# A change to a kernel

A Trainium2 kernel in Tile for eight cores. Each change is traced through the code before it is run; then its result is given, and at the end why.

## The inputs

From the reference program:

~~~python
kernel_name = 'mk_flamingo_gated_d1_seqx_r4_f548e4'
~~~

The reference program's inputs, by name, type and shape, before any split over the cores:

~~~text
x: bfloat16 [8, 256, 1024]
ctx_4096: bfloat16 [8, 256, 1024]
g_xattn: bfloat16 [1]
g_ffn: bfloat16 [1]
L0_xattn_Wt: bfloat16 [256, 256]
L0_xattn_Wp: bfloat16 [256, 256]
L0_xattn_Wg: bfloat16 [256, 256]
L0_xattn_Wz: bfloat16 [256, 32]
L0_xattn_gn_w: bfloat16 [256]
L0_xattn_gn_b: bfloat16 [256]
L0_ffn_W_base: bfloat16 [1024, 1024]
L0_ffn_b_base: bfloat16 [1024]
L0_ffn_W_router: bfloat16 [8, 1024]
L0_ffn_A_stack: bfloat16 [8, 16, 1024]
L0_ffn_B_stack: bfloat16 [8, 1024, 16]
~~~

## The kernel

This version passes the check below.

~~~python
import concourse.bass as bass
from concourse import mybir
from concourse.masks import make_identity
from concourse.libnrt import PhysicalAddress, logical_to_physical_core_id, get_dma_mask_from_physical
F32 = mybir.dt.float32
BF = mybir.dt.bfloat16
ALU = mybir.AluOpType
ACT = mybir.ActivationFunctionType
EPS = 1e-5
AXES = ("core_a", "core_b", "hbm")
def input_shard_spec():
    return {
        "x": (AXES, None, None),
        "ctx_4096": (AXES, None, None),
        "L0_ffn_W_base": (None, AXES),
        "L0_ffn_W_router": (None, AXES),
        "L0_ffn_A_stack": (None, None, AXES),
        "L0_ffn_B_stack": (None, AXES, None),
    }
def _route(arm):
    rank = arm.logical % 8
    base = arm.logical - rank
    tgt = logical_to_physical_core_id(base, 0, trn_type="TRN2")
    pa = PhysicalAddress.from_phys(tgt, node_id=0)
    masks = {
        r: get_dma_mask_from_physical(logical_to_physical_core_id(base + r, 0, trn_type="TRN2"), tgt)
        for r in range(1, 8)
    }
    return rank, pa, masks, sum(bin(m).count("1") for m in masks.values())
def kernel(tc, ins, outs):
    nc = tc.nc
    out = outs[0]
    V, S, G, T = nc.vector, nc.scalar, nc.gpsimd, nc.tensor
    E = mybir.EngineType
    with (
        tc.sbuf_pool(name="sb", bufs=1) as sb,
        tc.sbuf_pool(name="junk", bufs=2) as jk,
        tc.psum_pool(name="pZ", bufs=1) as ps_z,
        tc.psum_pool(name="pG", bufs=2) as ps_g,
        tc.psum_pool(name="pP", bufs=2) as ps_p,
        tc.psum_pool(name="pC", bufs=2) as ps_c,
        tc.manual_schedule(engines={E.PE, E.DVE, E.Activation, E.Pool, E.SP}),
    ):
        def tile(shape, dt, name):
            return sb.tile(shape, dt, name=name)
        x = [tile([128, 1024], BF, f"x{h}") for h in range(2)]
        c = [tile([128, 1024], BF, f"c{h}") for h in range(2)]
        wp = tile([128, 2, 256], BF, "wp")
        wg = tile([128, 2, 256], BF, "wg")
        wt = tile([128, 2, 256], BF, "wt")
        wz = tile([128, 2, 32], BF, "wz")
        wn = [tile([128, 4, 128], BF, f"wn{n}") for n in range(2)]
        an = tile([128, 128], BF, "an")
        rn = tile([8, 128], BF, "rn")
        bn = tile([128, 8, 16], BF, "bn")
        gg = tile([128, 2], BF, "gg")
        gnw = tile([128, 2], BF, "gnw")
        gnb = tile([128, 2], BF, "gnb")
        bbr = tile([1, 1024], BF, "bbr")
        wnv = ins["L0_ffn_W_base"].rearrange("(n b p) d -> n p b d", n=2, p=128)
        nc.sync.dma_start(out=x[0][:], in_=ins["x"][0, 0:128, :])
        nc.scalar.dma_start(out=gg[:, 0:1], in_=ins["g_xattn"][None, :].to_broadcast([128, 1]))
        nc.scalar.dma_start(out=gg[:, 1:2], in_=ins["g_ffn"][None, :].to_broadcast([128, 1]))
        nc.sync.dma_start(out=x[1][:], in_=ins["x"][0, 128:256, :])
        nc.scalar.dma_start(out=wz[:], in_=ins["L0_xattn_Wz"].rearrange("(h p) c -> p h c", p=128))
        nc.scalar.dma_start(out=bbr[:], in_=ins["L0_ffn_b_base"][None, :])
        nc.sync.dma_start(out=wp[:], in_=ins["L0_xattn_Wp"].rearrange("(h p) c -> p h c", p=128))
        nc.sync.dma_start(out=wg[:], in_=ins["L0_xattn_Wg"].rearrange("(h p) c -> p h c", p=128))
        nc.sync.dma_start(out=c[0][:], in_=ins["ctx_4096"][0, 0:128, :])
        nc.sync.dma_start(out=wt[:], in_=ins["L0_xattn_Wt"].rearrange("(h p) c -> p h c", p=128))
        nc.sync.dma_start(out=c[1][:], in_=ins["ctx_4096"][0, 128:256, :])
        nc.sync.dma_start(out=wn[0][:], in_=wnv[0])
        nc.sync.dma_start(out=an[:], in_=ins["L0_ffn_A_stack"].rearrange("e r d -> (e r) d"))
        nc.sync.dma_start(out=rn[:], in_=ins["L0_ffn_W_router"][:, :])
        nc.sync.dma_start(out=wn[1][:], in_=wnv[1])
        nc.sync.dma_start(out=bn[:], in_=ins["L0_ffn_B_stack"].rearrange("e p r -> p e r"))
        da = tile([128, 1], F32, "da")
        V.memset(da[:], 0.0)
        dz = tile([128, 512], BF, "dz")
        V.memset(dz[:], 0.0)
        S.activation(da[:], da[:], ACT.Exp)
        ident = tile([128, 128], BF, "ident")
        make_identity(nc, ident[:])
        G.dma_start(out=gnw[:], in_=ins["L0_xattn_gn_w"].rearrange("(h p) -> p h", p=128), allow_slow_non_contiguous=True)
        G.dma_start(out=gnb[:], in_=ins["L0_xattn_gn_b"].rearrange("(h p) -> p h", p=128), allow_slow_non_contiguous=True)
        ones = tile([128, 128], F32, "ones")
        onesn = tile([128, 128], F32, "onesn")
        V.memset(ones[:], 0.0)
        for g in range(4):
            V.memset(ones[32 * g:32 * g + 32, 32 * g:32 * g + 32], 1.0)
        V.tensor_scalar(onesn[:], ones[:], 1.0 / 32768, None, op0=ALU.mult)
        m8 = [tile([128, 8], F32, f"m8_{h}") for h in range(2)]
        for h in range(2):
            V.memset(m8[h][:], 3.0e38)
        mhalf = tile([128, 1], F32, "mhalf")
        V.memset(mhalf[:], -0.5)
        epsc = tile([128, 1], F32, "epsc")
        V.memset(epsc[:], EPS)
        onesr = tile([1, 128], BF, "onesr")
        V.memset(onesr[:], 1.0)
        zp, gp, pp, po, ph = {}, {}, {}, {}, {}
        def hsl(h):
            return slice(h * 128, (h + 1) * 128)
        def nsl(n):
            return slice(n * 512, (n + 1) * 512)
        def warm(dst, n):
            for _ in range(n):
                T.matmul(dst, lhsT=dz[:, 0:128], rhs=dz[:], start=True, stop=True)
        gp[0, 0] = ps_g.tile([128, 512], F32, name="pg")
        gp[0, 1] = ps_g.tile([128, 512], F32, name="pg")
        warm(gp[0, 0][:], 5)
        thb = tile([128, 1024], BF, "thb")
        th = tile([128, 2], F32, "th")
        th32 = tile([128, 1], F32, "th32")
        S.activation(th[:], gg[:], ACT.Tanh)
        for n in range(2):
            pbb = ps_c.tile([128, 512], F32, name="pt")
            T.matmul(pbb[:], lhsT=onesr[:], rhs=bbr[:, nsl(n)], start=True, stop=True)
            S.activation(thb[:, nsl(n)], pbb[:], ACT.Copy, scale=th[:, 1:2])
        warm(gp[0, 0][:], 2)
        stx = [tile([128, 2, 6], F32, f"stx{h}") for h in range(2)]
        mv = [tile([128, 2], F32, f"mv{h}") for h in range(2)]
        rs = [tile([128, 1], F32, f"rs{h}") for h in range(2)]
        mhl = [tile([128, 2], BF, f"mhl{h}") for h in range(2)]
        wpT = [tile([128, 256], BF, f"wpT{h}") for h in range(2)]
        wgT = tile([128, 2, 256], BF, "wgT")
        wph = [tile([128, 256], BF, f"wph{j}") for j in range(2)]
        wpl = [tile([128, 256], BF, f"wpl{j}") for j in range(2)]
        wzT = tile([128, 2, 32], BF, "wzT")
        bd = tile([128, 2, 128], BF, "bd")
        wztT = tile([128, 2, 256], BF, "wztT")
        gw = tile([128, 2], F32, "gw")
        gb = tile([128, 2], F32, "gb")
        def rsqrt_x(h):
            G.tensor_tensor(rs[h][:], rs[h][:], mhalf[:], op=ALU.pow)
        def transpose_w(w, pt):
            for j in range(2):
                for h in range(2):
                    T.transpose(pt[:, j, h * 128:(h + 1) * 128], w[:, h, j * 128:(j + 1) * 128], ident[:])
        V.transpose(wzT[:], wz[:])
        for h in range(2):
            V.tensor_tensor(
                bd[:, h, :].rearrange("p (g o) -> p g o", g=4),
                wzT[:, h:h + 1, :].to_broadcast([128, 4, 32]),
                ones[:].rearrange("p (g o) -> p g o", g=4), op=ALU.mult)
        V.tensor_scalar(th32[:], th[:, 1:2], 32.0, None, op0=ALU.mult)
        V.bn_stats(stx[0][:, 0, :], x[0][:, nsl(0)])
        V.bn_stats(stx[0][:, 1, :], x[0][:, nsl(1)])
        V.bn_stats(stx[1][:, 0, :], x[1][:, nsl(0)])
        V.bn_aggr(mv[0][:], stx[0][:])
        V.bn_stats(stx[1][:, 1, :], x[1][:, nsl(1)])
        V.tensor_scalar(rs[0][:], mv[0][:, 1:2], EPS, None, op0=ALU.add)
        rsqrt_x(0)
        V.bn_aggr(mv[1][:], stx[1][:])
        V.tensor_copy(mhl[0][:, 0:1], mv[0][:, 0:1])
        V.tensor_scalar(rs[1][:], mv[1][:, 1:2], EPS, None, op0=ALU.add)
        rsqrt_x(1)
        G.tensor_scalar(gw[:], gnw[:], th[:, 0:1], None, op0=ALU.mult)
        G.tensor_scalar(gb[:], gnb[:], th[:, 0:1], None, op0=ALU.mult)
        pt = ps_c.tile([128, 2, 256], BF, name="pt")
        transpose_w(wp, pt)
        for j in range(2):
            S.copy(wpT[j][:], pt[:, j, :])
        pt = ps_c.tile([128, 2, 256], BF, name="pt")
        transpose_w(wg, pt)
        S.activation(wph[0][:], wpT[0][:], ACT.Copy, scale=rs[0][:])
        S.copy(wgT[:], pt[:])
        V.tensor_copy(mhl[1][:, 0:1], mv[1][:, 0:1])
        V.scalar_tensor_tensor(wpl[0][:], wpT[0][:], rs[0][:], wph[0][:], op0=ALU.mult, op1=ALU.subtract)
        for h in range(2):
            V.tensor_tensor(mhl[h][:, 1:2], mv[h][:, 0:1], mhl[h][:, 0:1], op=ALU.subtract)
        V.tensor_scalar(wph[1][:], wpT[1][:], rs[1][:], None, op0=ALU.mult)
        V.scalar_tensor_tensor(wpl[1][:], wpT[1][:], rs[1][:], wph[1][:], op0=ALU.mult, op1=ALU.subtract)
        warm(gp[0, 0][:], 4)
        pt = ps_c.tile([128, 2, 256], F32, name="pt")
        for j in range(2):
            for h in range(2):
                T.matmul(pt[:, j, h * 128:(h + 1) * 128], lhsT=wt[:, h, j * 128:(j + 1) * 128], rhs=bd[:, h, :], start=True, stop=True)
        rec = [[tile([128, 8, 512], BF, f"rec{h}{n}") for n in range(2)] for h in range(2)]
        payA = tile([128, 648], BF, "payA")
        payB = tile([128, 640], BF, "payB")
        RA = tile([128, 8, 648], BF, "RA")
        RB = tile([128, 8, 640], BF, "RB")
        xr = [tile([128, 1024], BF, f"xr{h}") for h in range(2)]
        z = [tile([128, 1024], BF, f"z{h}") for h in range(2)]
        xrs = [tile([128, 1], F32, f"xrs{h}") for h in range(2)]
        sta = [[tile([128, 1], F32, f"sta{h}{n}") for n in range(2)] for h in range(2)]
        stz = [tile([128, 2], F32, f"stz{h}") for h in range(2)]
        gs = [[tile([128, 512], F32, f"gs{h}{n}") for n in range(2)] for h in range(2)]
        u = [[tile([128, 512], BF, f"u{h}{n}") for n in range(2)] for h in range(2)]
        x2c = [[tile([128, 512], BF, f"x2c{h}{n}") for n in range(2)] for h in range(2)]
        x2f = [[tile([128, 512], BF, f"x2f{h}{n}") for n in range(2)] for h in range(2)]
        x2T = [[tile([128, 4, 128], BF, f"x2T{h}{n}") for n in range(2)] for h in range(2)]
        r2 = [tile([128, 1], F32, f"r2_{h}") for h in range(2)]
        r2t = [tile([128, 1], F32, f"r2t_{h}") for h in range(2)]
        hT = [tile([128, 128], BF, f"hT{h}") for h in range(2)]
        pm = tile([128, 2], F32, "pm")
        names = "muez nvar nmzr nmxr k1 k2 t e rg agw s bias mean2".split()
        sm = [{k: tile([128, 2 if k == "muez" else 1], F32, f"{k}{h}") for k in names} for h in range(2)]
        def mm_g(h, n):
            if (h, n) not in gp:
                gp[h, n] = ps_g.tile([128, 512], F32, name="pg")
            for j in range(2):
                T.matmul(gp[h, n][:], lhsT=wgT[:, j, hsl(h)], rhs=c[j][:, nsl(n)], start=j == 0, stop=j == 1)
            S.copy(gs[h][n][:], gp[h, n][:])
        def mm_z(h):
            zp[h] = ps_z.tile([128, 1024], F32, name="pz")
            for n in range(2):
                for j in range(2):
                    T.matmul(zp[h][:, nsl(n)], lhsT=wztT[:, j, hsl(h)], rhs=c[j][:, nsl(n)], start=j == 0, stop=j == 1)
        def z_copy(h):
            S.activation(z[h][:], zp[h][:], ACT.Identity, accum_out=stz[h][:, 0:1])
        def z_square(h):
            jz = jk.tile([128, 1024], BF, name="jz")
            S.activation(jz[:], zp[h][:], ACT.Square, accum_out=stz[h][:, 1:2])
        def mm_pm():
            pmp = ps_c.tile([128, 2], F32, name="pt")
            for h in range(2):
                seq = [(w, j, i) for j in range(2) for w in (wph, wpl) for i in range(2)]
                for k, (w, j, i) in enumerate(seq):
                    T.matmul(pmp[:, h:h + 1], lhsT=w[j][:, hsl(h)], rhs=mhl[j][:, i:i + 1], start=k == 0, stop=k == 7)
            V.tensor_copy(pm[:], pmp[:])
        def mm_p(h, n, part=range(4)):
            if 0 in part:
                pp[h, n] = ps_p.tile([128, 512], F32, name="pp")
            for i, (w, j) in enumerate((w, j) for j in range(2) for w in (wph, wpl)):
                if i in part:
                    T.matmul(pp[h, n][:], lhsT=w[j][:, hsl(h)], rhs=x[j][:, nsl(n)], start=i == 0, stop=i == 3)
        def att_row(h, n):
            jp = jk.tile([128, 512], BF, name="jp")
            V.scalar_tensor_tensor(jp[:], pp[h, n][:], pm[:, h:h + 1], gs[h][n][:], op0=ALU.subtract, op1=ALU.mult, accum_out=sta[h][n][:])
        def residual(h):
            V.scalar_tensor_tensor(xr[h][:], c[h][:], th[:, 0:1], x[h][:], op0=ALU.mult, op1=ALU.add, accum_out=xrs[h][:])
        def z_group(h):
            m = sm[h]
            gz = ps_c.tile([128, 2], F32, name="pt")
            T.matmul(gz[:], lhsT=onesn[:], rhs=stz[h][:], start=True, stop=True)
            V.tensor_copy(m["muez"][:], gz[:])
            V.tensor_scalar(m["nmzr"][:], stz[h][:, 0:1], -1.0 / 1024, None, op0=ALU.mult)
            V.scalar_tensor_tensor(m["nvar"][:], m["muez"][:, 0:1], m["muez"][:, 0:1], m["muez"][:, 1:2], op0=ALU.mult, op1=ALU.subtract)
        def center(h):
            V.tensor_scalar(sm[h]["nmxr"][:], xrs[h][:], -1.0 / 1024, None, op0=ALU.mult)
        ga = {}
        def att_sum(h):
            ga[h] = ps_p.tile([128, 1], F32, name="pp")
            for n in range(2):
                T.matmul(ga[h][:], lhsT=ones[:], rhs=sta[h][n][:], start=n == 0, stop=n == 1)
        def att_group(h):
            m = sm[h]
            V.tensor_scalar(m["t"][:], ga[h][:], m["nvar"][:], -1.0, op0=ALU.mult, op1=ALU.mult)
            V.scalar_tensor_tensor(m["e"][:], ga[h][:], m["t"][:], epsc[:], op0=ALU.mult, op1=ALU.add)
            G.tensor_tensor(m["rg"][:], m["e"][:], mhalf[:], op=ALU.pow)
            V.tensor_tensor(m["agw"][:], ga[h][:], gw[:, h:h + 1], op=ALU.mult)
            V.scalar_tensor_tensor(m["k1"][:], m["nmzr"][:], -1.0, m["muez"][:, 0:1], op0=ALU.mult, op1=ALU.subtract)
            V.tensor_tensor(m["k2"][:], gb[:, h:h + 1], m["nmxr"][:], op=ALU.subtract)
        ss = [[tile([128, 1], F32, f"ss{h}{n}") for n in range(2)] for h in range(2)]
        def scale_shift(h):
            m = sm[h]
            V.tensor_tensor(m["s"][:], m["agw"][:], m["rg"][:], op=ALU.mult)
            V.scalar_tensor_tensor(m["bias"][:], m["s"][:], m["nmzr"][:], m["nmxr"][:], op0=ALU.mult, op1=ALU.add)
            for n in range(2):
                V.tensor_scalar(u[h][n][:], z[h][:, nsl(n)], m["s"][:], m["bias"][:], op0=ALU.mult, op1=ALU.add)
            for n in range(2):
                V.tensor_tensor(x2c[h][n][:], u[h][n][:], xr[h][:, nsl(n)], op=ALU.add)
            V.scalar_tensor_tensor(m["mean2"][:], m["s"][:], m["k1"][:], m["k2"][:], op0=ALU.mult, op1=ALU.add)
        def x2_transpose(h, n):
            px = ps_c.tile([128, 512], BF, name="pt")
            for k in range(4):
                T.transpose(px[:, k * 128:(k + 1) * 128], x2c[h][n][:, k * 128:(k + 1) * 128], ident[:])
            V.tensor_copy(x2T[h][n][:].rearrange("p k t -> p (k t)"), px[:])
        def norm2_sum(h):
            for n in range(2):
                jq = jk.tile([128, 512], BF, name="jq")
                S.activation(jq[:], x2c[h][n][:], ACT.Square, accum_out=ss[h][n][:])
        def norm2(h):
            G.tensor_scalar(ss[h][0][:], ss[h][0][:], ss[h][1][:], 1024 * EPS, op0=ALU.add, op1=ALU.add)
            G.tensor_tensor(r2[h][:], ss[h][0][:], mhalf[:], op=ALU.pow)
            G.tensor_tensor(r2t[h][:], r2[h][:], th32[:], op=ALU.mult)
        def add_back(h, n):
            V.scalar_tensor_tensor(x2f[h][n][:], x2c[h][n][:], sm[h]["mean2"][:], thb[:, nsl(n)], op0=ALU.add, op1=ALU.add)
        def mm_router(h):
            ph[h] = ps_c.tile([128, 136], F32, name="pt")
            for k in range(8):
                T.matmul(ph[h][:], lhsT=x2T[h][k // 4][:, k % 4, :], rhs=RA[:, k, 512:648], start=k == 0, stop=k == 7)
        def mm_base(h, n):
            po[h, n] = ps_g.tile([128, 512], F32, name="pg")
            for k in range(8):
                T.matmul(po[h, n][:], lhsT=x2T[h][k // 4][:, k % 4, :], rhs=(RA, RB)[n][:, k, 0:512], start=k == 0, stop=False)
        hw = [tile([128, 128], BF, f"hw{h}") for h in range(2)]
        mx = [tile([128, 8], F32, f"mx{h}") for h in range(2)]
        mr = [tile([128, 8], F32, f"mr{h}") for h in range(2)]
        dl = [tile([128, 8], F32, f"dl{h}") for h in range(2)]
        ex = [tile([128, 8], F32, f"ex{h}") for h in range(2)]
        cmb = [tile([128, 8], F32, f"cmb{h}") for h in range(2)]
        den = [tile([128, 1], F32, f"den{h}") for h in range(2)]
        def top2(h):
            lg = ph[h][:, 128:136]
            V.max(mx[h][:], lg)
            V.tensor_copy(m8[h][:, 0:2], mx[h][:, 0:2])
            V.tensor_scalar(dl[h][:], lg, mx[h][:, 0:1], 32.0, op0=ALU.subtract, op1=ALU.mult)
            V.match_replace(mr[h][:], in_to_replace=m8[h][:], in_values=lg, imm_value=-3.0e38)
            S.activation(ex[h][:], dl[h][:], ACT.Exp, scale=r2[h][:])
        def combine(h):
            V.scalar_tensor_tensor(cmb[h][:], mr[h][:], -2.9e38, ex[h][:], op0=ALU.is_le, op1=ALU.mult, accum_out=den[h][:])
            V.reciprocal(den[h][:], den[h][:])
            V.scalar_tensor_tensor(hw[h][:].rearrange("p (e r) -> p e r", e=8), ph[h][:, 0:128].rearrange("p (e r) -> p e r", e=8),
                                   den[h][:], cmb[h][:].unsqueeze(2).to_broadcast([128, 8, 16]), op0=ALU.mult, op1=ALU.mult)
        def hw_transpose(h):
            pl = ps_c.tile([128, 128], BF, name="pt")
            T.transpose(pl[:], hw[h][:], ident[:])
            V.tensor_copy(hT[h][:], pl[:])
        def mm_lora(h, n):
            T.matmul(po[h, n][:], lhsT=hT[h][:], rhs=RB[:, 4 * n:4 * n + 4, 512:640], start=False, stop=True)
        def output(cc, h, n):
            ot = tile([128, 512], BF, f"ot{h}{n}")
            V.scalar_tensor_tensor(ot[:], po[h, n][:], r2t[h][:], x2f[h][n][:], op0=ALU.mult, op1=ALU.add)
            for arm in tc.SwitchCoreId([E.Pool, E.SP], n=128):
                rank, pa, masks, total = _route(arm)
                rows, ns = hsl(h), nsl(n)
                if rank == 0:
                    nc.sync.dma_start(out=out[0, rows, ns], in_=ot[:])
                    cc.wait_inc(cc.sems[2 * h + n], total, acquire=[rec[h][n][:]])
                    nc.sync.dma_start(out=out[1:8, rows, ns].rearrange("b p d -> p b d"), in_=rec[h][n][:, 1:8, :])
                else:
                    cc.remote_dma(rec[h][n][:, rank, :], ot[:], remote_sem=cc.sems[2 * h + n],
                                  pid=pa.pnc, routing_id=pa.rid, dma_engine_mask=masks[rank])
        S.copy(wztT[:], pt[:])
        mm_g(0, 0)
        mm_g(0, 1)
        residual(0)
        mm_z(0)
        z_copy(0)
        pw = ps_c.tile([128, 648], BF, name="pt")
        for b in range(4):
            T.transpose(pw[:, b * 128:(b + 1) * 128], wn[0][:, b, :], ident[:])
        T.transpose(pw[:, 512:640], an[:], ident[:])
        T.transpose(pw[:, 640:648], rn[:], ident[0:8, 0:8])
        V.tensor_copy(payA[:], pw[:])
        mm_pm()
        mm_p(0, 0)
        mm_p(0, 1)
        z_square(0)
        att_row(0, 0)
        mm_g(1, 0)
        pw = ps_c.tile([128, 640], BF, name="pt")
        for b in range(4):
            T.transpose(pw[:, b * 128:(b + 1) * 128], wn[1][:, b, :], ident[:])
        T.transpose(pw[:, 512:640], bn[:].rearrange("p e r -> p (e r)"), ident[:])
        S.copy(payB[:, 0:512], pw[:, 0:512])
        S.activation(payB[:, 512:640], pw[:, 512:640], ACT.Copy, scale=2.0)
        att_row(0, 1)
        with tc.collective(replica_groups=[list(range(8))],
                           shared_outs=[RA[:], RB[:]] + [rec[h][n][:] for h in range(2) for n in range(2)], sems=6) as cc:
            incA = cc.remote_dma_broadcast_einops(RA[:], payA[:], remote_sem=cc.sems[4], repeat="R p f -> S p R f")
            z_group(0)
            center(0)
            att_sum(0)
            att_group(0)
            incB = cc.remote_dma_broadcast_einops(RB[:], payB[:], remote_sem=cc.sems[5], repeat="R p f -> S p R f")
            cc.wait_inc(cc.sems[4], incA, acquire=[RA[:]])
            cc.wait_inc(cc.sems[5], incB, acquire=[RB[:]])
            mm_g(1, 1)
            mm_p(1, 0)
            mm_z(1)
            scale_shift(0)
            x2_transpose(0, 0)
            x2_transpose(0, 1)
            norm2_sum(0)
            norm2(0)
            z_copy(1)
            mm_p(1, 1, (0, 1))
            mm_router(0)
            mm_p(1, 1, (2, 3))
            att_row(1, 0)
            top2(0)
            z_square(1)
            att_row(1, 1)
            combine(0)
            mm_base(0, 0)
            hw_transpose(0)
            add_back(0, 0)
            mm_lora(0, 0)
            output(cc, 0, 0)
            z_group(1)
            att_sum(1)
            residual(1)
            center(1)
            att_group(1)
            mm_base(0, 1)
            mm_lora(0, 1)
            add_back(0, 1)
            output(cc, 0, 1)
            scale_shift(1)
            x2_transpose(1, 0)
            x2_transpose(1, 1)
            norm2_sum(1)
            norm2(1)
            mm_router(1)
            add_back(1, 0)
            top2(1)
            mm_base(1, 0)
            combine(1)
            hw_transpose(1)
            mm_lora(1, 0)
            output(cc, 1, 0)
            add_back(1, 1)
            mm_base(1, 1)
            mm_lora(1, 1)
            output(cc, 1, 1)
~~~

## The check

Each version is built for the chip and then run in the instruction-level simulator with its race detector on. The run must end, and the outputs must be finite and agree with the reference within bounds. A version can fail by a data race, a semaphore race, a deadlock, NaN or inf, wrong values, a read of memory that it has not written, or a refusal by the build. The simulator fills memory that was never written with NaN and refuses most reads of bytes that still belong to an earlier tile. Tile gives a tile its slot at its first write; tiles of one tag take their slots in the order in which the code first writes them, while other ready work may be reordered; a deadlock over slots is found when the kernel is built.

## Change 1, to the kernel above

~~~diff
--- before.py
+++ after.py
@@ -57,30 +57,30 @@
         gnw = tile([128, 2], BF, "gnw")
         gnb = tile([128, 2], BF, "gnb")
         bbr = tile([1, 1024], BF, "bbr")
-        wnv = ins["L0_ffn_W_base"].rearrange("(n b p) d -> n p b d", n=2, p=128)
-        nc.sync.dma_start(out=x[0][:], in_=ins["x"][0, 0:128, :])
-        nc.scalar.dma_start(out=gg[:, 0:1], in_=ins["g_xattn"][None, :].to_broadcast([128, 1]))
-        nc.scalar.dma_start(out=gg[:, 1:2], in_=ins["g_ffn"][None, :].to_broadcast([128, 1]))
-        nc.sync.dma_start(out=x[1][:], in_=ins["x"][0, 128:256, :])
-        nc.scalar.dma_start(out=wz[:], in_=ins["L0_xattn_Wz"].rearrange("(h p) c -> p h c", p=128))
-        nc.scalar.dma_start(out=bbr[:], in_=ins["L0_ffn_b_base"][None, :])
-        nc.sync.dma_start(out=wp[:], in_=ins["L0_xattn_Wp"].rearrange("(h p) c -> p h c", p=128))
-        nc.sync.dma_start(out=wg[:], in_=ins["L0_xattn_Wg"].rearrange("(h p) c -> p h c", p=128))
-        nc.sync.dma_start(out=c[0][:], in_=ins["ctx_4096"][0, 0:128, :])
-        nc.sync.dma_start(out=wt[:], in_=ins["L0_xattn_Wt"].rearrange("(h p) c -> p h c", p=128))
-        nc.sync.dma_start(out=c[1][:], in_=ins["ctx_4096"][0, 128:256, :])
-        nc.sync.dma_start(out=wn[0][:], in_=wnv[0])
-        nc.sync.dma_start(out=an[:], in_=ins["L0_ffn_A_stack"].rearrange("e r d -> (e r) d"))
-        nc.sync.dma_start(out=rn[:], in_=ins["L0_ffn_W_router"][:, :])
-        nc.sync.dma_start(out=wn[1][:], in_=wnv[1])
-        nc.sync.dma_start(out=bn[:], in_=ins["L0_ffn_B_stack"].rearrange("e p r -> p e r"))
         da = tile([128, 1], F32, "da")
         V.memset(da[:], 0.0)
         dz = tile([128, 512], BF, "dz")
         V.memset(dz[:], 0.0)
         S.activation(da[:], da[:], ACT.Exp)
+        wnv = ins["L0_ffn_W_base"].rearrange("(n b p) d -> n p b d", n=2, p=128)
+        nc.sync.dma_start(out=x[0][:], in_=ins["x"][0, 0:128, :])
+        nc.scalar.dma_start(out=wz[:], in_=ins["L0_xattn_Wz"].rearrange("(h p) c -> p h c", p=128))
+        nc.sync.dma_start(out=x[1][:], in_=ins["x"][0, 128:256, :])
+        nc.scalar.dma_start(out=wg[:], in_=ins["L0_xattn_Wg"].rearrange("(h p) c -> p h c", p=128))
+        nc.scalar.dma_start(out=bbr[:], in_=ins["L0_ffn_b_base"][None, :])
+        nc.sync.dma_start(out=wp[:], in_=ins["L0_xattn_Wp"].rearrange("(h p) c -> p h c", p=128))
+        nc.sync.dma_start(out=c[0][:], in_=ins["ctx_4096"][0, 0:128, :])
+        nc.sync.dma_start(out=c[1][:], in_=ins["ctx_4096"][0, 128:256, :])
+        nc.sync.dma_start(out=wt[:], in_=ins["L0_xattn_Wt"].rearrange("(h p) c -> p h c", p=128))
+        nc.sync.dma_start(out=an[:], in_=ins["L0_ffn_A_stack"].rearrange("e r d -> (e r) d"))
+        nc.sync.dma_start(out=rn[:], in_=ins["L0_ffn_W_router"][:, :])
+        nc.sync.dma_start(out=wn[0][:], in_=wnv[0])
+        nc.sync.dma_start(out=wn[1][:], in_=wnv[1])
+        nc.sync.dma_start(out=bn[:], in_=ins["L0_ffn_B_stack"].rearrange("e p r -> p e r"))
         ident = tile([128, 128], BF, "ident")
         make_identity(nc, ident[:])
+        G.dma_start(out=gg[:, 0:1], in_=ins["g_xattn"][None, :].to_broadcast([128, 1]))
+        G.dma_start(out=gg[:, 1:2], in_=ins["g_ffn"][None, :].to_broadcast([128, 1]))
         G.dma_start(out=gnw[:], in_=ins["L0_xattn_gn_w"].rearrange("(h p) -> p h", p=128), allow_slow_non_contiguous=True)
         G.dma_start(out=gnb[:], in_=ins["L0_xattn_gn_b"].rearrange("(h p) -> p h", p=128), allow_slow_non_contiguous=True)
         ones = tile([128, 128], F32, "ones")
@@ -108,16 +108,10 @@
                 T.matmul(dst, lhsT=dz[:, 0:128], rhs=dz[:], start=True, stop=True)
         gp[0, 0] = ps_g.tile([128, 512], F32, name="pg")
         gp[0, 1] = ps_g.tile([128, 512], F32, name="pg")
-        warm(gp[0, 0][:], 5)
+        warm(gp[0, 0][:], 9)
         thb = tile([128, 1024], BF, "thb")
         th = tile([128, 2], F32, "th")
         th32 = tile([128, 1], F32, "th32")
-        S.activation(th[:], gg[:], ACT.Tanh)
-        for n in range(2):
-            pbb = ps_c.tile([128, 512], F32, name="pt")
-            T.matmul(pbb[:], lhsT=onesr[:], rhs=bbr[:, nsl(n)], start=True, stop=True)
-            S.activation(thb[:, nsl(n)], pbb[:], ACT.Copy, scale=th[:, 1:2])
-        warm(gp[0, 0][:], 2)
         stx = [tile([128, 2, 6], F32, f"stx{h}") for h in range(2)]
         mv = [tile([128, 2], F32, f"mv{h}") for h in range(2)]
         rs = [tile([128, 1], F32, f"rs{h}") for h in range(2)]
@@ -137,49 +131,56 @@
             for j in range(2):
                 for h in range(2):
                     T.transpose(pt[:, j, h * 128:(h + 1) * 128], w[:, h, j * 128:(j + 1) * 128], ident[:])
-        V.transpose(wzT[:], wz[:])
-        for h in range(2):
-            V.tensor_tensor(
-                bd[:, h, :].rearrange("p (g o) -> p g o", g=4),
-                wzT[:, h:h + 1, :].to_broadcast([128, 4, 32]),
-                ones[:].rearrange("p (g o) -> p g o", g=4), op=ALU.mult)
-        V.tensor_scalar(th32[:], th[:, 1:2], 32.0, None, op0=ALU.mult)
         V.bn_stats(stx[0][:, 0, :], x[0][:, nsl(0)])
         V.bn_stats(stx[0][:, 1, :], x[0][:, nsl(1)])
+        V.bn_aggr(mv[0][:], stx[0][:])
         V.bn_stats(stx[1][:, 0, :], x[1][:, nsl(0)])
-        V.bn_aggr(mv[0][:], stx[0][:])
-        V.bn_stats(stx[1][:, 1, :], x[1][:, nsl(1)])
         V.tensor_scalar(rs[0][:], mv[0][:, 1:2], EPS, None, op0=ALU.add)
         rsqrt_x(0)
+        V.bn_stats(stx[1][:, 1, :], x[1][:, nsl(1)])
+        V.tensor_copy(mhl[0][:, 0:1], mv[0][:, 0:1])
         V.bn_aggr(mv[1][:], stx[1][:])
-        V.tensor_copy(mhl[0][:, 0:1], mv[0][:, 0:1])
+        V.transpose(wzT[:], wz[:])
         V.tensor_scalar(rs[1][:], mv[1][:, 1:2], EPS, None, op0=ALU.add)
         rsqrt_x(1)
-        G.tensor_scalar(gw[:], gnw[:], th[:, 0:1], None, op0=ALU.mult)
-        G.tensor_scalar(gb[:], gnb[:], th[:, 0:1], None, op0=ALU.mult)
         pt = ps_c.tile([128, 2, 256], BF, name="pt")
         transpose_w(wp, pt)
         for j in range(2):
             S.copy(wpT[j][:], pt[:, j, :])
         pt = ps_c.tile([128, 2, 256], BF, name="pt")
         transpose_w(wg, pt)
+        S.activation(th[:], gg[:], ACT.Tanh)
+        S.copy(wgT[:], pt[:])
         S.activation(wph[0][:], wpT[0][:], ACT.Copy, scale=rs[0][:])
-        S.copy(wgT[:], pt[:])
+        for n in range(2):
+            pbb = ps_p.tile([128, 512], F32, name="pp")
+            T.matmul(pbb[:], lhsT=onesr[:], rhs=bbr[:, nsl(n)], start=True, stop=True)
+            S.activation(thb[:, nsl(n)], pbb[:], ACT.Copy, scale=th[:, 1:2])
+        G.tensor_scalar(gw[:], gnw[:], th[:, 0:1], None, op0=ALU.mult)
+        G.tensor_scalar(gb[:], gnb[:], th[:, 0:1], None, op0=ALU.mult)
+        for h in range(2):
+            V.tensor_tensor(
+                bd[:, h, :].rearrange("p (g o) -> p g o", g=4),
+                wzT[:, h:h + 1, :].to_broadcast([128, 4, 32]),
+                ones[:].rearrange("p (g o) -> p g o", g=4), op=ALU.mult)
         V.tensor_copy(mhl[1][:, 0:1], mv[1][:, 0:1])
         V.scalar_tensor_tensor(wpl[0][:], wpT[0][:], rs[0][:], wph[0][:], op0=ALU.mult, op1=ALU.subtract)
+        V.tensor_scalar(wph[1][:], wpT[1][:], rs[1][:], None, op0=ALU.mult)
         for h in range(2):
             V.tensor_tensor(mhl[h][:, 1:2], mv[h][:, 0:1], mhl[h][:, 0:1], op=ALU.subtract)
-        V.tensor_scalar(wph[1][:], wpT[1][:], rs[1][:], None, op0=ALU.mult)
         V.scalar_tensor_tensor(wpl[1][:], wpT[1][:], rs[1][:], wph[1][:], op0=ALU.mult, op1=ALU.subtract)
-        warm(gp[0, 0][:], 4)
+        V.tensor_scalar(th32[:], th[:, 1:2], 32.0, None, op0=ALU.mult)
+        warm(gp[0, 0][:], 6)
         pt = ps_c.tile([128, 2, 256], F32, name="pt")
         for j in range(2):
             for h in range(2):
                 T.matmul(pt[:, j, h * 128:(h + 1) * 128], lhsT=wt[:, h, j * 128:(j + 1) * 128], rhs=bd[:, h, :], start=True, stop=True)
         rec = [[tile([128, 8, 512], BF, f"rec{h}{n}") for n in range(2)] for h in range(2)]
-        payA = tile([128, 648], BF, "payA")
+        payR = tile([128, 136], BF, "payR")
+        payA = tile([128, 512], BF, "payA")
         payB = tile([128, 640], BF, "payB")
-        RA = tile([128, 8, 648], BF, "RA")
+        RR = tile([128, 8, 136], BF, "RR")
+        RA = tile([128, 8, 512], BF, "RA")
         RB = tile([128, 8, 640], BF, "RB")
         xr = [tile([128, 1024], BF, f"xr{h}") for h in range(2)]
         z = [tile([128, 1024], BF, f"z{h}") for h in range(2)]
@@ -194,7 +195,7 @@
         r2 = [tile([128, 1], F32, f"r2_{h}") for h in range(2)]
         r2t = [tile([128, 1], F32, f"r2t_{h}") for h in range(2)]
         hT = [tile([128, 128], BF, f"hT{h}") for h in range(2)]
-        pm = tile([128, 2], F32, "pm")
+        pm = [tile([128, 1], F32, f"pm{h}") for h in range(2)]
         names = "muez nvar nmzr nmxr k1 k2 t e rg agw s bias mean2".split()
         sm = [{k: tile([128, 2 if k == "muez" else 1], F32, f"{k}{h}") for k in names} for h in range(2)]
         def mm_g(h, n):
@@ -213,13 +214,12 @@
         def z_square(h):
             jz = jk.tile([128, 1024], BF, name="jz")
             S.activation(jz[:], zp[h][:], ACT.Square, accum_out=stz[h][:, 1:2])
-        def mm_pm():
-            pmp = ps_c.tile([128, 2], F32, name="pt")
-            for h in range(2):
-                seq = [(w, j, i) for j in range(2) for w in (wph, wpl) for i in range(2)]
-                for k, (w, j, i) in enumerate(seq):
-                    T.matmul(pmp[:, h:h + 1], lhsT=w[j][:, hsl(h)], rhs=mhl[j][:, i:i + 1], start=k == 0, stop=k == 7)
-            V.tensor_copy(pm[:], pmp[:])
+        def mm_pm(h):
+            pmp = ps_c.tile([128, 1], F32, name="pt")
+            seq = [(w, j, i) for j in range(2) for w in (wph, wpl) for i in range(2)]
+            for k, (w, j, i) in enumerate(seq):
+                T.matmul(pmp[:], lhsT=w[j][:, hsl(h)], rhs=mhl[j][:, i:i + 1], start=k == 0, stop=k == 7)
+            V.tensor_copy(pm[h][:], pmp[:])
         def mm_p(h, n, part=range(4)):
             if 0 in part:
                 pp[h, n] = ps_p.tile([128, 512], F32, name="pp")
@@ -228,7 +228,7 @@
                     T.matmul(pp[h, n][:], lhsT=w[j][:, hsl(h)], rhs=x[j][:, nsl(n)], start=i == 0, stop=i == 3)
         def att_row(h, n):
             jp = jk.tile([128, 512], BF, name="jp")
-            V.scalar_tensor_tensor(jp[:], pp[h, n][:], pm[:, h:h + 1], gs[h][n][:], op0=ALU.subtract, op1=ALU.mult, accum_out=sta[h][n][:])
+            V.scalar_tensor_tensor(jp[:], pp[h, n][:], pm[h][:], gs[h][n][:], op0=ALU.subtract, op1=ALU.mult, accum_out=sta[h][n][:])
         def residual(h):
             V.scalar_tensor_tensor(xr[h][:], c[h][:], th[:, 0:1], x[h][:], op0=ALU.mult, op1=ALU.add, accum_out=xrs[h][:])
         def z_group(h):
@@ -252,16 +252,19 @@
             G.tensor_tensor(m["rg"][:], m["e"][:], mhalf[:], op=ALU.pow)
             V.tensor_tensor(m["agw"][:], ga[h][:], gw[:, h:h + 1], op=ALU.mult)
             V.scalar_tensor_tensor(m["k1"][:], m["nmzr"][:], -1.0, m["muez"][:, 0:1], op0=ALU.mult, op1=ALU.subtract)
-            V.tensor_tensor(m["k2"][:], gb[:, h:h + 1], m["nmxr"][:], op=ALU.subtract)
         ss = [[tile([128, 1], F32, f"ss{h}{n}") for n in range(2)] for h in range(2)]
         def scale_shift(h):
             m = sm[h]
             V.tensor_tensor(m["s"][:], m["agw"][:], m["rg"][:], op=ALU.mult)
             V.scalar_tensor_tensor(m["bias"][:], m["s"][:], m["nmzr"][:], m["nmxr"][:], op0=ALU.mult, op1=ALU.add)
             for n in range(2):
-                V.tensor_scalar(u[h][n][:], z[h][:, nsl(n)], m["s"][:], m["bias"][:], op0=ALU.mult, op1=ALU.add)
+                if h == 0:
+                    V.tensor_scalar(u[h][n][:], z[h][:, nsl(n)], m["s"][:], m["bias"][:], op0=ALU.mult, op1=ALU.add)
+                else:
+                    S.activation(u[h][n][:], z[h][:, nsl(n)], ACT.Identity, bias=m["bias"][:], scale=m["s"][:])
             for n in range(2):
                 V.tensor_tensor(x2c[h][n][:], u[h][n][:], xr[h][:, nsl(n)], op=ALU.add)
+            V.tensor_tensor(m["k2"][:], gb[:, h:h + 1], m["nmxr"][:], op=ALU.subtract)
             V.scalar_tensor_tensor(m["mean2"][:], m["s"][:], m["k1"][:], m["k2"][:], op0=ALU.mult, op1=ALU.add)
         def x2_transpose(h, n):
             px = ps_c.tile([128, 512], BF, name="pt")
@@ -277,11 +280,14 @@
             G.tensor_tensor(r2[h][:], ss[h][0][:], mhalf[:], op=ALU.pow)
             G.tensor_tensor(r2t[h][:], r2[h][:], th32[:], op=ALU.mult)
         def add_back(h, n):
-            V.scalar_tensor_tensor(x2f[h][n][:], x2c[h][n][:], sm[h]["mean2"][:], thb[:, nsl(n)], op0=ALU.add, op1=ALU.add)
+            if h == 0:
+                V.scalar_tensor_tensor(x2f[h][n][:], x2c[h][n][:], sm[h]["mean2"][:], thb[:, nsl(n)], op0=ALU.add, op1=ALU.add)
+            else:
+                G.tensor_tensor(x2f[h][n][:], x2c[h][n][:], thb[:, nsl(n)], op=ALU.add)
         def mm_router(h):
             ph[h] = ps_c.tile([128, 136], F32, name="pt")
             for k in range(8):
-                T.matmul(ph[h][:], lhsT=x2T[h][k // 4][:, k % 4, :], rhs=RA[:, k, 512:648], start=k == 0, stop=k == 7)
+                T.matmul(ph[h][:], lhsT=x2T[h][k // 4][:, k % 4, :], rhs=RR[:, k, :], start=k == 0, stop=k == 7)
         def mm_base(h, n):
             po[h, n] = ps_g.tile([128, 512], F32, name="pg")
             for k in range(8):
@@ -308,12 +314,17 @@
         def hw_transpose(h):
             pl = ps_c.tile([128, 128], BF, name="pt")
             T.transpose(pl[:], hw[h][:], ident[:])
-            V.tensor_copy(hT[h][:], pl[:])
+            S.copy(hT[h][:], pl[:])
         def mm_lora(h, n):
             T.matmul(po[h, n][:], lhsT=hT[h][:], rhs=RB[:, 4 * n:4 * n + 4, 512:640], start=False, stop=True)
         def output(cc, h, n):
             ot = tile([128, 512], BF, f"ot{h}{n}")
-            V.scalar_tensor_tensor(ot[:], po[h, n][:], r2t[h][:], x2f[h][n][:], op0=ALU.mult, op1=ALU.add)
+            if h == 0:
+                V.scalar_tensor_tensor(ot[:], po[h, n][:], r2t[h][:], x2f[h][n][:], op0=ALU.mult, op1=ALU.add)
+            else:
+                v = jk.tile([128, 512], BF, name="v")
+                S.activation(v[:], po[h, n][:], ACT.Identity, bias=sm[h]["mean2"][:], scale=r2t[h][:])
+                V.tensor_tensor(ot[:], v[:], x2f[h][n][:], op=ALU.add)
             for arm in tc.SwitchCoreId([E.Pool, E.SP], n=128):
                 rank, pa, masks, total = _route(arm)
                 rows, ns = hsl(h), nsl(n)
@@ -324,45 +335,51 @@
                 else:
                     cc.remote_dma(rec[h][n][:, rank, :], ot[:], remote_sem=cc.sems[2 * h + n],
                                   pid=pa.pnc, routing_id=pa.rid, dma_engine_mask=masks[rank])
-        S.copy(wztT[:], pt[:])
+        gpt = pt
         mm_g(0, 0)
         mm_g(0, 1)
+        S.copy(wztT[:], gpt[:])
         residual(0)
+        pw = ps_c.tile([128, 136], BF, name="pt")
+        T.transpose(pw[:, 0:128], an[:], ident[:])
+        T.transpose(pw[:, 128:136], rn[:], ident[0:8, 0:8])
+        V.tensor_copy(payR[:], pw[:])
         mm_z(0)
         z_copy(0)
-        pw = ps_c.tile([128, 648], BF, name="pt")
-        for b in range(4):
-            T.transpose(pw[:, b * 128:(b + 1) * 128], wn[0][:, b, :], ident[:])
-        T.transpose(pw[:, 512:640], an[:], ident[:])
-        T.transpose(pw[:, 640:648], rn[:], ident[0:8, 0:8])
-        V.tensor_copy(payA[:], pw[:])
-        mm_pm()
+        mm_pm(0)
         mm_p(0, 0)
         mm_p(0, 1)
         z_square(0)
         att_row(0, 0)
+        pw = ps_c.tile([128, 512], BF, name="pt")
+        for b in range(4):
+            T.transpose(pw[:, b * 128:(b + 1) * 128], wn[0][:, b, :], ident[:])
+        S.copy(payA[:], pw[:])
         mm_g(1, 0)
-        pw = ps_c.tile([128, 640], BF, name="pt")
-        for b in range(4):
-            T.transpose(pw[:, b * 128:(b + 1) * 128], wn[1][:, b, :], ident[:])
-        T.transpose(pw[:, 512:640], bn[:].rearrange("p e r -> p (e r)"), ident[:])
-        S.copy(payB[:, 0:512], pw[:, 0:512])
-        S.activation(payB[:, 512:640], pw[:, 512:640], ACT.Copy, scale=2.0)
         att_row(0, 1)
         with tc.collective(replica_groups=[list(range(8))],
-                           shared_outs=[RA[:], RB[:]] + [rec[h][n][:] for h in range(2) for n in range(2)], sems=6) as cc:
-            incA = cc.remote_dma_broadcast_einops(RA[:], payA[:], remote_sem=cc.sems[4], repeat="R p f -> S p R f")
+                           shared_outs=[RR[:], RA[:], RB[:]] + [rec[h][n][:] for h in range(2) for n in range(2)], sems=7) as cc:
+            incR = cc.remote_dma_broadcast_einops(RR[:], payR[:], remote_sem=cc.sems[4], repeat="R p f -> S p R f")
+            incA = cc.remote_dma_broadcast_einops(RA[:], payA[:], remote_sem=cc.sems[5], repeat="R p f -> S p R f")
             z_group(0)
             center(0)
             att_sum(0)
             att_group(0)
-            incB = cc.remote_dma_broadcast_einops(RB[:], payB[:], remote_sem=cc.sems[5], repeat="R p f -> S p R f")
-            cc.wait_inc(cc.sems[4], incA, acquire=[RA[:]])
-            cc.wait_inc(cc.sems[5], incB, acquire=[RB[:]])
+            pw = ps_c.tile([128, 640], BF, name="pt")
+            for b in range(4):
+                T.transpose(pw[:, b * 128:(b + 1) * 128], wn[1][:, b, :], ident[:])
+            T.transpose(pw[:, 512:640], bn[:].rearrange("p e r -> p (e r)"), ident[:])
+            S.copy(payB[:, 0:512], pw[:, 0:512])
+            S.activation(payB[:, 512:640], pw[:, 512:640], ACT.Copy, scale=2.0)
+            incB = cc.remote_dma_broadcast_einops(RB[:], payB[:], remote_sem=cc.sems[6], repeat="R p f -> S p R f")
+            cc.wait_inc(cc.sems[4], incR, acquire=[RR[:]])
+            cc.wait_inc(cc.sems[5], incA, acquire=[RA[:]])
+            cc.wait_inc(cc.sems[6], incB, acquire=[RB[:]])
             mm_g(1, 1)
             mm_p(1, 0)
             mm_z(1)
             scale_shift(0)
+            mm_pm(1)
             x2_transpose(0, 0)
             x2_transpose(0, 1)
             norm2_sum(0)
@@ -379,31 +396,33 @@
             mm_base(0, 0)
             hw_transpose(0)
             add_back(0, 0)
-            mm_lora(0, 0)
-            output(cc, 0, 0)
             z_group(1)
             att_sum(1)
+            mm_lora(0, 0)
+            att_group(1)
+            output(cc, 0, 0)
             residual(1)
             center(1)
-            att_group(1)
             mm_base(0, 1)
             mm_lora(0, 1)
+            scale_shift(1)
             add_back(0, 1)
             output(cc, 0, 1)
-            scale_shift(1)
+            add_back(1, 0)
+            wl = ps_c.tile([128, 512], F32, name="pt")
+            warm(wl[:], 6)
             x2_transpose(1, 0)
             x2_transpose(1, 1)
             norm2_sum(1)
             norm2(1)
+            add_back(1, 1)
             mm_router(1)
-            add_back(1, 0)
             top2(1)
             mm_base(1, 0)
             combine(1)
             hw_transpose(1)
             mm_lora(1, 0)
             output(cc, 1, 0)
-            add_back(1, 1)
             mm_base(1, 1)
             mm_lora(1, 1)
             output(cc, 1, 1)
~~~

### Trace

1. Hunks in order.
   - Loads: `da`/`dz` memsets and the Exp move ahead of the DMAs. `wg` goes to the scalar queue, `gg` to the gpsimd queue after `make_identity`, and the `c`, `wt`, `an`, `rn`, `wn` order changes.
   - Warm counts 5→9 and 4→6. `th`, `thb`, `bd` and `th32` move later, and the `pbb` tiles change from tag `pt` to tag `pp`.
   - `payA`/`RA` [.,648] split into `payR`/`RR` (136) and `payA`/`RA` (512). `pm` becomes two [128,1] tiles and `mm_pm` takes `h`.
   - `k2` moves to `scale_shift`. For h=1, `u` goes to ScalarE, `add_back` to GpSimd, and `output` uses junk tile `v`. The `hT` copy goes to ScalarE.
   - The body is reordered: `S.copy(wztT)` after two `mm_g`, `sems=7`, `mm_pm(1)` after `scale_shift(0)`, `att_group(1)` before `center(1)`, and a new `wl` tile under tag `pt`.

2. Is every early operand written before its first read? `gg` has two gpsimd DMAs, printed before `S.activation(th[:], gg[:], ACT.Tanh)`. `th` then feeds `thb`, `gw`, `gb`, `th32` and `residual(0)`, all printed after it. `onesr` is set before `pbb` reads it. `bd` reads `wzT`, written by the earlier `V.transpose`, and `ones`, set earlier still. `wph[0]` needs `rs[0]`, from `rsqrt_x(0)` above it. `wg` is read only by `transpose_w`. Nothing is read ahead of its writer.

3. Can the preamble form a cycle across in-order queues? ScalarE: the `da` Exp, three DMAs, two `wpT` copies, `th`, `wgT`, `wph[0]`, two `thb`. GpSimd: identity, four DMAs, two pows, `gw`, `gb`. `th` waits for a GpSimd DMA that precedes the pows, and `gw` waits for `th`. VectorE runs the bn chain into `rs` first, with `wpl[0]` after `wph[0]`. Each edge points to an earlier printed line, so no cycle arises.

4. PSUM space: `pz` is 1024 fp32, 2 banks; `pg`, `pp` and `pt` are 2 banks each. That makes 8 of 8, unchanged. `wl` at 512 fp32 fits one bank.

5. Tag `pt`, two slots, in first-write order: wp(1), wg(2), gpt(3), payR(4), pm0(5), wn0(6), gz0(7), wn1(8), pm1(9), px00(10), px01(11), ph0(12), pl0(13), gz1(14), wl(15), px10(16), px11(17), ph1(18), pl1(19).
   - Tile 3 needs tile 1 freed by the `wpT` copies. Tile 4 needs `wgT`.
   - Tile 5 needs tile 3 freed by `S.copy(wztT[:], gpt[:])`. That copy sits behind two `gs` copies, whose matmuls precede it on TensorE, and `mm_z(0)` waits for it too. The name `gpt` holds tile 3.
   - Tile 6 needs the `payR` copy, after `residual(0)` on VectorE. Tile 7 needs the `pm[0]` copy. Tile 8 needs `S.copy(payA)`. Tile 9 needs the `muez` copy.
   - Tile 10 needs both `payB` copies. Tile 11 needs the `pm[1]` copy, which VectorE issues before its `x2T` copies. Tiles 12 and 13 need those `x2T` copies.
   - Tile 14 needs ph0's last reader, in `combine(0)`. Could `combine(0)` depend on `z_group(1)`? It reads `mr`, `ex` and `ph0`, so no.
   - Tile 15 needs the `hT[0]` copy, tile 16 needs `muez` of h=1, tile 17 needs only the `wl` matmuls, and tiles 18 and 19 need `x2T` copies.
   All releases are printed before the claimants, and the ring turns.

6. Tag `pp`: pbb0, pbb1, pp00, pp01, ga0, pp10, pp11, ga1. pp00 and pp01 wait for the `thb` activations; ga0 for `att_row(0,0)`; pp10 for `att_row(0,1)`; pp11 for `att_group(0)`; ga1 for `att_row(1,0)`. That last row needs `pm[1]`, from `mm_pm(1)`, ahead on both TensorE and VectorE. The same holds of `pg`: po10 waits for `output(0,0)`, po11 for `output(0,1)`, both earlier.

7. Does the split payload keep its indices? `pw[:, 0:128]` is A transposed and `pw[:, 128:136]` the router. `rhs=RR[:, k, :]` is 136 wide and fills `ph[h]` [128,136], so `lg = ph[h][:, 128:136]` is still the router. `RA[:, k, 0:512]` spans all of `RA`. The transposes write even runs of 2-byte elements from 4-byte boundaries, which the Trainium skill's PSUM page gives as the case where each element lands at its own address.

8. Semaphores: outputs use `cc.sems[2 * h + n]`, 0 to 3; R, A and B use 4, 5 and 6; `sems=7` covers them. Each increment has its own wait with its own acquire: `incR`/`RR`, `incA`/`RA`, `incB`/`RB`. Could a core wait before sending B? All three sends are printed before all three waits. B's chain (TensorE transposes, two ScalarE copies) needs `att_sum(0)` and `gz0`, neither fed by a receive. The engine that runs `wait_inc` is not printed, but no peer's send lies behind a wait on that peer's later work.

9. `att_group(1)` now precedes `center(1)`. Does it read `nmxr`? Its remaining lines read `ga`, `nvar`, `e`, `gw`, `nmzr` and `muez`, all from `att_sum(1)` and `z_group(1)` or earlier. `k2` is now in `scale_shift`, and `scale_shift(1)` follows `residual(1)` and `center(1)`. For h=0, `center(0)` is inside the earlier block. Order holds.

10. Values for h=1. Old result: `po*r2t + (x2c + mean2 + thb)`. New: `v = po*r2t + mean2` on ScalarE, `x2f = x2c + thb` on GpSimd, `ot = v + x2f`. The same sum with one more bf16 rounding, and `x2f` was bf16 already. `u` keeps `s*z + bias`, as ACTIVATE computes `func(scale * in + bias)`. `pm` per half uses the same eight terms per column.

11. Operand legality: GpSimd reads `x2c` and `thb` and writes `x2f`, all SBUF, so the ban on PSUM is kept. ScalarE reads `po` and `pl` from PSUM, as the Trainium skill's PSUM page allows for any aligned dtype. Bias and scale are fp32 [128,1] tiles. Junk gains two 1 KiB slots and `RR`/`payR` are small.

12. GpSimd order near the end: on rank 0, a wait inside `output(cc, 0, 1)` might hold `add_back(1, 0)` and `norm2(1)`. Are peers' (0,1) sends dependent on rank 0's h=1 work? They depend on RR, RA and RB, already sent. The hold ends.

13. Accumulation groups: `mm_base(0,0)` stays open while `hw_transpose(0)`, `gz1` and `ga1` run, but these are in tags `pt` and `pp`, other banks. `warm(wl)` runs after `mm_lora(0,1)`, also in its own bank. No open group loses its bits.

14. No fault emerged. The riskiest new access is the `pm[1]` read in `att_row(1, 0)`, closed by `mm_pm(1)` standing ahead of it on TensorE and VectorE; next is `wl`, written and never read, whose slot needs only its own matmuls. What remains open is unseen builder limits and the extra rounding. The forecast is a pass.

Verdict before the run: it passes the check (chance of passing: 87 in 100).

### Result

The version passed the check.

## Why change 1 passed

A near version read memory that it had not written, or went out of bounds:

~~~text
concourse.bass_interp.WorkerFailure: Worker process crashed during simulation: 1 (exit code 1), 2 (exit code 1), 4 (exit code 1), 5 (exit code 1), 7 (exit code 1), 8 (exit code 1)
Worker 1 raised RuntimeError: Attempt to read data for sbuf tensor nmxr1_326 (id: 122) accessed memory that's uninitialized
(The other workers' errors are in this exception's `raised`, and on stderr.)
~~~

From that version to this one (the hunks that bear on the fault; 4 others are left out):

~~~diff
--- before.py
+++ after.py
@@ -249,5 +253,4 @@
             V.tensor_tensor(m["agw"][:], ga[h][:], gw[:, h:h + 1], op=ALU.mult)
             V.scalar_tensor_tensor(m["k1"][:], m["nmzr"][:], -1.0, m["muez"][:, 0:1], op0=ALU.mult, op1=ALU.subtract)
-            V.tensor_tensor(m["k2"][:], gb[:, h:h + 1], m["nmxr"][:], op=ALU.subtract)
         ss = [[tile([128, 1], F32, f"ss{h}{n}") for n in range(2)] for h in range(2)]
         def scale_shift(h):
@@ -262,4 +265,5 @@
             for n in range(2):
                 V.tensor_tensor(x2c[h][n][:], u[h][n][:], xr[h][:, nsl(n)], op=ALU.add)
+            V.tensor_tensor(m["k2"][:], gb[:, h:h + 1], m["nmxr"][:], op=ALU.subtract)
             V.scalar_tensor_tensor(m["mean2"][:], m["s"][:], m["k1"][:], m["k2"][:], op0=ALU.mult, op1=ALU.add)
         def x2_transpose(h, n):
~~~

The place most likely to break is the statistic `nmxr` of half 1. The body now runs `att_group(1)` before `output(cc, 0, 0)`, `residual(1)` and `center(1)`. `center` is the writer of `sm[h]["nmxr"]`.

The near version differs from this one by six hunks, two of them printed; the four left out do not bear on the fault, so its calls are taken to stand in this same order, and the message agrees with that. There `att_group` still held `V.tensor_tensor(m["k2"][:], gb[:, h:h + 1], m["nmxr"][:], op=ALU.subtract)`. For h=1 that line reads `nmxr` ahead of its only write. The message names that tensor, `nmxr1_326`, as uninitialized.

The passing version moves the line into `scale_shift`, after the `x2c` additions and before `mean2`, the only reader of `k2`. `scale_shift(1)` is called after `center(1)`, so both `bias` and `k2` read a written value. For h=0, `center(0)` already stands before `att_group(0)`.

In the kernel before the change the same `k2` line stood in `att_group` and was safe, because `center(1)` preceded `att_group(1)`.

The deciding rule comes from the message and the stated check: for most reads, a tile that its own core writes must be written by a line that the code issues before the line that reads it, and dependency tracking does not order a read after a later-printed write.

On a chip. No chip run of this version is shown, and a pass in the simulator leaves that open.

The trace in hindsight. Step 9 decided it: it asked whether the moved `att_group(1)` still reads `nmxr`, and placed `k2` behind `center(1)`.

Step 9 has a slip: "all from `att_sum(1)` and `z_group(1)` or earlier" is untrue of `e`, which `att_group` itself writes, just before the pow. Its list also leaves out `t`, `epsc` and `mhalf`; none of these is late.

Step 12's "The hold ends" is false: by default `cc.wait_inc` executes nothing, so it holds no GpSimd work; later accesses to `rec[h][n]`, here the `nc.sync` store, wait.

Step 8's "engine that runs `wait_inc`" falls away likewise. Step 14 named `pm[1]` and `wl` as the riskiest accesses and left out `nmxr`. The pass settles its doubts on rounding and builder limits, in the check only.

To carry over. When a reorder moves a call ahead of a statistic's writer, list every tile that the helper reads and find each one's write above the new call, for each value of h; a read may have to move to a later helper.
